# A change to a kernel

A Trainium2 kernel in Tile for eight cores. Each change is traced through the code before it is run; then its result is given, and at the end why.

## The reference

~~~python
import numpy as np
import jax
import jax.numpy as jnp
def _softmax(x, axis=-1):
    return jax.nn.softmax(x, axis=axis)
def _gelu(x):
    return jax.nn.gelu(x, approximate=True)
def _silu(x):
    return jax.nn.silu(x)
def _sigmoid(x):
    return jax.nn.sigmoid(x)
def _layernorm(x, axis=-1, eps=1e-05):
    m = jnp.mean(x, axis=axis, keepdims=True)
    v = jnp.var(x, axis=axis, keepdims=True)
    return (x - m) / jnp.sqrt(v + eps)
def _scatter_add(tgt, idx, src, axis=0):
    return tgt.at[idx].add(src)
def _segment_sum(src, seg, n):
    return jax.ops.segment_sum(src, seg, n)
kernel_name = 'mk_seq_postln_d1_jaxref_r8_bf8921'
def setup_float32(seed: int=0):
    np.random.seed(seed)
    _w = jnp.asarray
    def _L0_attn_setup():
        import jax, jax.numpy as jnp
        import numpy as np
        DIM = 128
        HEADS = 16
        DIM_HEAD = 64
        key = jax.random.key(0)
        ks = jax.random.split(key, 6)
        inner = HEADS * DIM_HEAD
        s = lambda fan_in: 1.0 / np.sqrt(fan_in)
        return {'x': jax.random.normal(ks[0], (4, 512, DIM), dtype=jnp.float32), 'W_qkv': jax.random.normal(ks[1], (DIM, inner * 3), dtype=jnp.float32) * s(DIM), 'W_f': jax.random.normal(ks[2], (DIM_HEAD, DIM_HEAD), dtype=jnp.float32) * s(DIM_HEAD), 'b_f': jax.random.normal(ks[3], (DIM_HEAD,), dtype=jnp.float32) * 0.01, 'W_out': jax.random.normal(ks[4], (inner, DIM), dtype=jnp.float32) * s(inner), 'b_out': jax.random.normal(ks[5], (DIM,), dtype=jnp.float32) * 0.01}
    _L0_attn_in = _L0_attn_setup()
    def _L0_ffn_setup():
        import jax, jax.numpy as jnp
        import numpy as np
        NUM_EXPERTS = 8
        TOP_K = 2
        key = jax.random.key(0)
        ks = jax.random.split(key, 6)
        B, S, D, F = (2, 256, 128, 512)
        E = NUM_EXPERTS
        sd = 1.0 / np.sqrt(D)
        sf = 1.0 / np.sqrt(F)
        return {'x': jax.random.normal(ks[0], (B, S, D), dtype=jnp.float32), 'gate_w': jax.random.normal(ks[1], (E, D), dtype=jnp.float32) * sd, 'w1': jax.random.uniform(ks[2], (F, E, D), dtype=jnp.float32, minval=-sd, maxval=sd), 'b1': jax.random.uniform(ks[3], (E, F), dtype=jnp.float32, minval=-sd, maxval=sd), 'w2': jax.random.uniform(ks[4], (D, E, F), dtype=jnp.float32, minval=-sf, maxval=sf), 'b2': jax.random.uniform(ks[5], (E, D), dtype=jnp.float32, minval=-sf, maxval=sf)}
    _L0_ffn_in = _L0_ffn_setup()
    _d = {'L0_attn_x': _L0_attn_in['x'], 'L0_attn_W_qkv': _L0_attn_in['W_qkv'], 'L0_attn_W_f': _L0_attn_in['W_f'], 'L0_attn_b_f': _L0_attn_in['b_f'], 'L0_attn_W_out': _L0_attn_in['W_out'], 'L0_attn_b_out': _L0_attn_in['b_out'], 'L0_ffn_gate_w': _L0_ffn_in['gate_w'], 'L0_ffn_w1': _L0_ffn_in['w1'], 'L0_ffn_b1': _L0_ffn_in['b1'], 'L0_ffn_w2': _L0_ffn_in['w2'], 'L0_ffn_b2': _L0_ffn_in['b2']}
    _x0 = _d['L0_attn_x']
    _d['L0_attn_x'] = jax.random.normal(jax.random.fold_in(jax.random.key(0), 1), (8, 512, 128), dtype=_x0.dtype)
    del _x0
    return _d
def reference_float32(L0_attn_x, L0_attn_W_qkv, L0_attn_W_f, L0_attn_b_f, L0_attn_W_out, L0_attn_b_out, L0_ffn_gate_w, L0_ffn_w1, L0_ffn_b1, L0_ffn_w2, L0_ffn_b2):
    def _L0_attn_ref(x, W_qkv, W_f, b_f, W_out, b_out):
        import jax, jax.numpy as jnp
        import numpy as np
        DIM = 128
        HEADS = 16
        DIM_HEAD = 64
        B, N, C = x.shape
        H, D = (HEADS, DIM_HEAD)
        qkv = x @ W_qkv
        q, k, v = jnp.split(qkv, 3, axis=-1)
        reshape = lambda t: t.reshape(B, N, H, D).transpose(0, 2, 1, 3)
        q, k, v = (reshape(q), reshape(k), reshape(v))
        fmap = lambda t: jax.nn.relu(t @ W_f + b_f)
        q = fmap(q)
        k = fmap(k)
        kv = jnp.einsum('bhnd,bhne->bhde', k, v)
        out = jnp.einsum('bhnd,bhde->bhne', q, kv)
        k_sum = k.sum(axis=2)
        normalizer = jnp.einsum('bhnd,bhd->bhn', q, k_sum)
        out = out / (normalizer[..., None] + 1e-06)
        out = out.transpose(0, 2, 1, 3).reshape(B, N, H * D)
        return out @ W_out + b_out
    def _L0_ffn_ref(x, gate_w, w1, b1, w2, b2):
        import jax, jax.numpy as jnp
        import numpy as np
        NUM_EXPERTS = 8
        TOP_K = 2
        logits = jnp.einsum('bsd,ed->bse', x, gate_w)
        probs = jax.nn.softmax(logits, axis=-1)
        topk_probs, topk_idx = jax.lax.top_k(probs, TOP_K)
        oh = jax.nn.one_hot(topk_idx, NUM_EXPERTS, dtype=x.dtype)
        h = jnp.einsum('bsd,fed,bske->bskf', x, w1, oh)
        h = h + jnp.take(b1, topk_idx, axis=0)
        h = jax.nn.gelu(h)
        y = jnp.einsum('bskf,def,bske->bskd', h, w2, oh)
        y = y + jnp.take(b2, topk_idx, axis=0)
        out = jnp.sum(y * topk_probs[..., None], axis=-2)
        return out
    x = L0_attn_x
    x = _layernorm(x + _L0_attn_ref(x, L0_attn_W_qkv, L0_attn_W_f, L0_attn_b_f, L0_attn_W_out, L0_attn_b_out), axis=-1)
    x = _layernorm(x + _L0_ffn_ref(x, L0_ffn_gate_w, L0_ffn_w1, L0_ffn_b1, L0_ffn_w2, L0_ffn_b2), axis=-1)
    return x
_drawn_inputs = setup_float32
def setup_float32(seed=0):
    import zlib
    import numpy as np
    out = dict(_drawn_inputs(seed))
    spreads = {}
    factors = {'L0_attn_b_f': 8.0, 'L0_attn_b_out': 4.464, 'L0_ffn_b1': 7.025, 'L0_ffn_b2': 4.959}
    for name, (base, spread) in spreads.items():
        noise = np.random.default_rng([zlib.crc32(name.encode()), seed]).standard_normal(out[name].shape)
        drawn = base * np.exp(spread * noise) if base else spread * noise
        out[name] = jnp.asarray(drawn.astype(out[name].dtype))
    for name, factor in factors.items():
        out[name] = (out[name] * factor).astype(out[name].dtype)
    return out
def setup_inputs():
    return {k: jnp.asarray(v).astype(jnp.bfloat16) for k, v in setup_float32(0).items()}
def reference(**inputs):
    out = reference_float32(**{k: v.astype(jnp.float32) for k, v in inputs.items()})
    return jax.tree.map(lambda v: v.astype(jnp.bfloat16), out)
~~~

## The kernel

This version passes the check below.

~~~python
import concourse.bass as bass
from concourse import mybir
from concourse.masks import make_identity
from collections import deque
from contextlib import ExitStack
F32 = mybir.dt.float32
BF = mybir.dt.bfloat16
A = mybir.ActivationFunctionType
ALU = mybir.AluOpType
AX = mybir.AxisListType
def input_shard_spec():
    return {"L0_attn_x": (("core_a", "core_b", "hbm"), None, None)}
def kernel(tc, ins, outs):
    nc = tc.nc
    x = ins["L0_attn_x"]
    wqkv = ins["L0_attn_W_qkv"]
    wf = ins["L0_attn_W_f"]
    bfv = ins["L0_attn_b_f"]
    wo = ins["L0_attn_W_out"]
    bo = ins["L0_attn_b_out"]
    gw = ins["L0_ffn_gate_w"]
    w1 = ins["L0_ffn_w1"]
    b1 = ins["L0_ffn_b1"]
    w2 = ins["L0_ffn_w2"]
    b2 = ins["L0_ffn_b2"]
    out = outs[0]
    ET = mybir.EngineType
    with ExitStack() as st:
        cp = st.enter_context(tc.sbuf_pool(name="const", bufs=1))
        wk = st.enter_context(tc.sbuf_pool(name="work", bufs=3))
        sm = st.enter_context(tc.sbuf_pool(name="small", bufs=2))
        pp = st.enter_context(tc.psum_pool(name="pp", bufs=1))
        bankA = [pp.tile([128, 1024], F32, name=f"ba{i}") for i in range(2)]
        bankB = [pp.tile([128, 512], F32, name=f"bb{i}") for i in range(4)]
        ring = {"a": 0, "b": 0}
        def C(shape, dt, name):
            return cp.tile(shape, dt, name=name)
        def PA():
            ring["a"] += 1
            return bankA[(ring["a"] - 1) % 2]
        def PB():
            ring["b"] += 1
            return bankB[(ring["b"] - 1) % 4]
        def T16(p, n):
            return p[:].bitcast(BF)[:, 0:n * 128].rearrange("p (t c) -> p t c", t=n)
        xtm = C([128, 4, 128], BF, "xtm")
        xT = C([128, 4, 128], BF, "xT")
        xTn = C([128, 4, 128], BF, "xTn")
        wqkT = C([128, 16, 128], BF, "wqkT")
        wf2 = C([128, 64], BF, "wf2")
        w1n = C([128, 4, 8, 128], BF, "w1n")
        w1s = C([128, 8, 4, 128], BF, "w1s")
        wv = C([128, 1024], BF, "wv")
        wos = C([128, 8, 128], BF, "wos")
        w2T = C([128, 32, 128], BF, "w2T")
        w1T = C([128, 4096], BF, "w1T")
        brep = C([128, 128], BF, "brep")
        nb = C([128, 64], BF, "nb")
        bx = C([128, 2], F32, "bx")
        b512 = C([128, 1], F32, "b512")
        borep = C([128, 128], BF, "borep")
        b2p = C([128, 128], BF, "b2p")
        bgp = C([128, 128], BF, "bgp")
        bgs = C([128, 128], BF, "bgs")
        gwT = C([128, 8], BF, "gwT")
        cst = C([128, 128], BF, "cst")
        ones = C([128, 1], BF, "ones")
        ident = C([128, 128], BF, "ident")
        warm = C([128, 8], F32, "warm")
        wrm = C([128, 128], BF, "wrm")
        sel = C([128, 2], F32, "sel")
        mh = C([128, 4], F32, "mh")
        rec = C([128, 64], BF, "rec")
        kvT = C([128, 8, 128], BF, "kvT")
        x1m = C([128, 4, 129], BF, "x1m")
        gatep = C([128, 4, 128], BF, "gatep")
        wqf = C([128, 2048], BF, "wqf")
        kp = C([128, 4, 1024], BF, "kp")
        qp = C([128, 8, 512], BF, "qp")
        qs = C([128, 8, 512], BF, "qs")
        Kd = C([128, 8, 2], BF, "Kd")
        gt = C([128, 1024], BF, "gt")
        rn = C([128, 64], F32, "rn")
        M = C([128, 8, 128], BF, "M")
        x1T = C([128, 4, 128], BF, "x1T")
        acc = C([128, 4, 128], F32, "acc")
        accb = C([128, 4, 128], F32, "accb")
        gate = C([128, 4, 8], F32, "gate")
        of = C([128, 4, 128], BF, "of")
        every = [C([64, 8, 2, 128], BF, f"every{h}") for h in range(4)]
        ms = st.enter_context(ExitStack())
        ms.enter_context(tc.manual_schedule(engines={ET.PE, ET.Activation, ET.DVE, ET.Pool, ET.SP}))
        nc.sync.dma_start(out=wqkT[:, 8:16, :], in_=wqkv[:, 1024:2048], transpose=True)
        nc.scalar.dma_start(out=wf2[:], in_=wf[:, :].unsqueeze(0).broadcast_to([2, 64, 64]))
        nc.scalar.dma_start(out=xtm[:], in_=x[0].rearrange("(p t) c -> p t c", t=4))
        nc.vector.memset(warm[:], 0.0)
        nc.scalar.activation(warm[:], warm[:], A.Gelu_apprx_tanh)
        nc.vector.memset(wrm[:], 0.0)
        nc.vector.memset(cst[:], 1.0 / 128)
        nc.vector.memset(ones[:], 1.0)
        nc.vector.memset(bgp[:], 0.0)
        nc.vector.memset(bgs[:], 0.0)
        nc.vector.memset(b2p[:], 0.0)
        nc.gpsimd.dma_start(out=brep[:], in_=bfv[:].unsqueeze(0).unsqueeze(0).broadcast_to([128, 2, 64]))
        make_identity(nc, ident[:])
        nc.gpsimd.dma_start(out=bgp[0:32, :], in_=b1[:, :].rearrange("e (t f) -> (e t) f", f=128))
        nc.gpsimd.dma_start(out=bgp[32:40, :], in_=gw[:, :])
        nc.gpsimd.dma_start(out=borep[:], in_=bo[:].unsqueeze(0).broadcast_to([128, 128]))
        nc.gpsimd.dma_start(out=b2p[0:8, :], in_=b2[:, :])
        nc.sync.dma_start(out=wqkT[:, 0:8, :], in_=wqkv[:, 0:1024], transpose=True)
        w1r = w1[:, :, :].rearrange("(t p) e d -> p t e d", p=128)
        for h in range(2):
            nc.sync.dma_start(out=w1n[:, :, 4 * h:4 * h + 4, :], in_=w1r[:, :, 4 * h:4 * h + 4, :])
        nc.sync.dma_start(out=wv[:], in_=wqkv[:, 2048:3072])
        nc.sync.dma_start(out=wos[:], in_=wo[:, :].rearrange("(j p) c -> p j c", p=128))
        nc.vector.memset(sel[:], 0.0)
        nc.vector.memset(sel[0:64, 0:1], 1.0)
        nc.vector.memset(sel[64:128, 1:2], 1.0)
        nc.vector.memset(mh[:], -0.5)
        nc.vector.memset(kvT[:], 0.0)
        nc.vector.memset(x1m[:], 1.0)
        nc.vector.memset(gatep[:], 0.0)
        pw = bankB[3]
        for i in range(27):
            nc.tensor.matmul(pw[:, 0:128], wrm[:], wrm[:], start=True, stop=True)
        wqf4 = wqf[:].rearrange("p (g j r d) -> p g r j d", g=2, r=2, d=64)
        def fold(g, dst):
            for b in range(8):
                for r in range(2):
                    rs = slice(64 * r, 64 * r + 64)
                    nc.tensor.matmul(dst[r][:, b * 64:(b + 1) * 64], wqkT[rs, g * 8 + b, :], wf2[rs, :], start=True, stop=True)
        pfk = [bankB[0], bankB[1]]
        fold(1, pfk)
        pbc = bankB[3]
        nc.tensor.matmul(pbc[:, 0:1], brep[:], cst[:, 0:1], start=True, stop=True)
        nc.vector.tensor_scalar(nb[:], brep[:, 0:64], -1.0, None, ALU.mult)
        pxt = T16(bankB[2], 4)
        for t in range(4):
            nc.tensor.transpose(pxt[:, t], xtm[:, t], ident[:])
        pfk4 = [p[:].rearrange("p (j d) -> p j d", j=8) for p in pfk]
        nc.scalar.activation(wqf4[:, 1, 0, 0:4], pfk4[0][:, 0:4], A.Copy)
        nc.scalar.activation(wqf4[:, 1, 0, 4:8], pfk4[0][:, 4:8], A.Copy)
        nc.vector.tensor_copy(wqf4[:, 1, 1, 0:4], pfk4[1][:, 0:4])
        for t in range(4):
            nc.tensor.matmul(pbc[:, 1:2], xtm[:, t], ones[:], start=(t == 0), stop=(t == 3))
        nc.vector.tensor_copy(bx[:], pbc[:, 0:2])
        bcol, xcol = bx[:, 0:1], bx[:, 1:2]
        nc.vector.tensor_copy(xT[:], pxt)
        nc.vector.tensor_copy(wqf4[:, 1, 1, 4:8], pfk4[1][:, 4:8])
        for m in range(2):
            nc.gpsimd.tensor_copy(
                xTn[:, 2 * m:2 * m + 2].rearrange("p o (r q) -> p o r q", r=2),
                xT[:, 2 * m:2 * m + 2].rearrange("p r (q o) -> p o r q", o=2))
        xT2 = xTn[:].rearrange("p t n -> p (t n)")
        nc.gpsimd.tensor_copy(bgs[0:32, :], bgp[0:32, :])
        nc.gpsimd.tensor_tensor(bgs[32:40, 1:128], bgp[32:40, 0:127], bgp[32:40, 127:128].broadcast_to([8, 127]), ALU.subtract)
        for i in range(4):
            nc.tensor.matmul(bankA[1][:, 0:128], wrm[:], wrm[:], start=True, stop=True)
        pfq = bankA[0]
        fold(0, [pfq[:, 0:512], pfq[:, 512:1024]])
        pfq4 = pfq[:].rearrange("p (r j d) -> p r j d", r=2, d=64)
        for hj in range(2):
            nc.scalar.activation(wqf4[:, 0, :, 4 * hj:4 * hj + 4], pfq4[:, :, 4 * hj:4 * hj + 4], A.Copy)
        nb8 = nb[:].unsqueeze(1).broadcast_to([128, 8, 64])
        def ksum(g, t):
            for j in range(4 * g, 4 * g + 4):
                nc.tensor.matmul(pks[:, 4 * j + t:4 * j + t + 1], kp[:, t, j * 128:(j + 1) * 128], ones[:], start=True, stop=True)
        def GT(g, *ts):
            for t in ts:
                nc.tensor.matmul(pG[g][:, 0:512], xtm[:, t], kp[:, t, g * 512:(g + 1) * 512], start=(t == 0), stop=(t == 3))
        def gt_ev(g):
            nc.vector.scalar_tensor_tensor(
                gt[:, g * 512:(g + 1) * 512].rearrange("p (h d) -> p h d", h=8), brep[:, 0:64].unsqueeze(1).broadcast_to([128, 8, 64]), xcol,
                pG[g][:].rearrange("p (h d) -> p h d", h=8), ALU.mult, ALU.add)
        def kq_k(i, b):
            g, t = divmod(i, 4)
            pk = bankB[b]
            nc.tensor.matmul(pk[:], xT[:, t], wqf[:, 1024 + g * 512:1024 + (g + 1) * 512], start=True, stop=True)
            nc.vector.tensor_tensor(
                kp[:, t, g * 512:(g + 1) * 512].rearrange("p (h d) -> p h d", h=8),
                pk[:].rearrange("p (h d) -> p h d", h=8), nb8, ALU.max)
        def kq_q(i):
            pq = bankA[(i + 1) % 2]
            for j in (2 * i, 2 * i + 1):
                nc.tensor.matmul(pq[:, 512 * (j % 2):512 * (j % 2) + 512], wqf[:, j * 128:(j + 1) * 128], xT2, start=True, stop=True)
            nc.scalar.activation(qp[:, 2 * i:2 * i + 2].rearrange("p j n -> p (j n)"), pq[:], A.Relu, bias=bcol)
        def dummy(n):
            for i in range(n):
                nc.tensor.matmul(bankA[1][:, 0:128], wrm[:], wrm[:], start=True, stop=True)
        pG = [bankB[3], bankB[1]]
        kq_k(0, 0)
        kq_k(1, 2)
        kq_k(2, 1)
        kq_q(0)
        kq_k(3, 0)
        kq_q(1)
        pbg = T16(bankB[3], 1)[:, 0]
        nc.tensor.transpose(pbg, bgs[:], ident[:])
        nc.vector.tensor_copy(w1s[:, :, :, 0:1].rearrange("p e t o -> p (e t o)"), pbg[:, 0:32])
        nc.vector.tensor_copy(gwT[:], pbg[:, 32:40])
        kq_k(4, 2)
        kq_k(5, 1)
        kq_q(2)
        GT(0, 0, 1)
        kq_k(6, 0)
        GT(0, 2)
        kq_k(7, 2)
        GT(0, 3)
        gt_ev(0)
        kq_q(3)
        pks = bankB[0][:, 0:32]
        for t in range(4):
            ksum(0, t)
        GT(1, 0, 1)
        for t in range(4):
            ksum(1, t)
        GT(1, 2, 3)
        w2f = w2[:, :, :].rearrange("d e f -> d (e f)")
        for q in range(4):
            e0_, e1_ = 2 * q, 2 * q + 2
            nc.gpsimd.tensor_tensor(
                w1s[:, e0_:e1_, :, 1:128].rearrange("p e t d -> p t e d"),
                w1n[:, :, e0_:e1_, 0:127],
                w1n[:, :, e0_:e1_, 127:128].broadcast_to([128, 4, 2, 127]),
                ALU.subtract,
            )
            nc.sync.dma_start(
                out=w1T[:, q * 1024:(q + 1) * 1024].rearrange("p (b f) -> p b f", f=128),
                in_=w1s[:, e0_:e1_].rearrange("p e t d -> p (e t d)"),
                transpose=True,
            )
            if q < 2:
                nc.sync.dma_start(out=w2T[:, q * 16:(q + 1) * 16, :], in_=w2f[:, q * 2048:(q + 1) * 2048], transpose=True)
        nc.vector.tensor_scalar(b512[:], bcol, 512.0, None, ALU.mult)
        ks1 = C([128, 8], F32, "ks1")
        nc.vector.reduce_sum(ks1[:], pks.rearrange("p (j t) -> p j t", t=4), axis=AX.X)
        nc.vector.scalar_tensor_tensor(
            Kd[:], ks1[:].unsqueeze(2).broadcast_to([128, 8, 2]), b512[:, 0:1],
            sel[:].unsqueeze(1).broadcast_to([128, 8, 2]), ALU.add, ALU.mult)
        ring["b"] = 2
        pkv = {}
        def kv_mm(g):
            pkv[g] = PB()
            for j in range(4):
                jj = 4 * g + j
                nc.tensor.matmul(pkv[g][:, j * 128:(j + 1) * 128], wv[:, jj * 128:(jj + 1) * 128], gt[:, jj * 128:(jj + 1) * 128], start=True, stop=True)
        def kv_ev(g):
            p3 = pkv[g][:].rearrange("p (j d) -> p j d", j=4)
            sl = slice(4 * g, 4 * g + 4)
            nc.scalar.activation(kvT[0:64, sl, 0:64], p3[0:64, :, 0:64], A.Copy)
            nc.scalar.activation(kvT[64:128, sl, 64:128], p3[64:128, :, 64:128], A.Copy)
        Mf = M[:].rearrange("p j c -> p (j c)")
        def M_mm(g):
            p = bankA[g]
            for j in range(4):
                jj = 4 * g + j
                nc.tensor.matmul(p[:, j * 128:(j + 1) * 128], kvT[:, jj], wos[:, jj], start=True, stop=True)
            nc.scalar.activation(Mf[:, g * 512:(g + 1) * 512], p[:, 0:512], A.Copy)
        def norm(ts):
            n0, n1 = 16 * ts[0], 16 * ts[-1] + 16
            pn = PB()
            for t in ts:
                for j in range(8):
                    c = 16 * t - n0 + 2 * j
                    nc.tensor.matmul(pn[:, c:c + 2], qp[:, j, t * 128:(t + 1) * 128], Kd[:, j], start=True, stop=True)
            def ev():
                nc.vector.tensor_scalar_add(rn[:, n0:n1], pn[:, 0:n1 - n0], 1e-6)
                with nc.allow_low_precision(reason="bf16 matmul operand"):
                    nc.vector.reciprocal(rec[:, n0:n1], rn[:, n0:n1])
            return ev
        pf = [None] * 4
        def bcast(t):
            p = T16(PB(), 8)
            for j in range(8):
                for r in range(2):
                    c = t * 16 + 2 * j + r
                    nc.tensor.transpose(p[64 * r:64 * r + 64, j], rec[:, c:c + 1].broadcast_to([128, 64]), ident[:])
            tok = slice(t * 128, (t + 1) * 128)
            return lambda: nc.vector.tensor_tensor(qs[:, :, tok], qp[:, :, t * 128:(t + 1) * 128], p, ALU.mult)
        def final(t):
            p = PA() if t < 2 else PB()
            o = p[:, 0:128]
            pf[t] = o
            nc.tensor.matmul(o, xT2[:, t * 128:(t + 1) * 128], ident[:], start=True, stop=False)
            nc.tensor.matmul(o, cst[:], borep[:], start=False, stop=False)
            for j in range(8):
                nc.tensor.matmul(o, qs[:, j, t * 128:(t + 1) * 128], M[:, j], start=False, stop=(j == 7))
        mvs = {}
        def bn(key, src):
            bst = sm.tile([128, 6], F32, name="bst")
            nc.vector.bn_stats(bst[:], src)
            mvs[key] = bst
        def agg(key):
            bst = mvs.pop(key)
            mv = sm.tile([128, 2], F32, name="mv")
            ve = sm.tile([128, 1], F32, name="ve")
            rstd = sm.tile([128, 1], F32, name="rstd")
            nc.vector.bn_aggr(mv[:], bst[:])
            nc.vector.tensor_scalar_add(ve[:], mv[:, 1:2], 1e-5)
            nc.gpsimd.tensor_tensor(rstd[:], ve[:], mh[:, 0:1], ALU.pow)
            mvs[key] = (mv, rstd)
        def stats(key, src):
            bn(key, src)
            agg(key)
        def apply1(t):
            mv, rstd = mvs.pop(("a", t))
            nc.vector.tensor_scalar(x1m[:, t, 1:129], pf[t], mv[:, 0:1], rstd[:, 0:1], ALU.subtract, ALU.mult)
        pts = {}
        def trP(t):
            pts[t] = pt = T16(PB(), 1)[:, 0]
            nc.tensor.transpose(pt, x1m[:, t, 0:128], ident[:])
        def trC(t):
            nc.vector.tensor_copy(x1T[:, t], pts.pop(t))
        def tr(t):
            trP(t)
            trC(t)
        kv_mm(0)
        kv_ev(0)
        n0 = norm([0])
        gt_ev(1)
        n0()
        norm([1, 2, 3])()
        kv_mm(1)
        kv_ev(1)
        m0 = bcast(0)
        M_mm(0)
        M_mm(1)
        m0()
        bcast(1)()
        m2 = bcast(2)
        ring["a"] = 0
        final(0)
        m2()
        bn(("a", 0), pf[0])
        m3 = bcast(3)
        final(1)
        agg(("a", 0))
        m3()
        final(2)
        bn(("a", 1), pf[1])
        apply1(0)
        agg(("a", 1))
        final(3)
        tr(0)
        bn(("a", 2), pf[2])
        rt = {}
        def logits(hf):
            rt[hf] = pl = PB()
            for tt in range(2):
                nc.tensor.matmul(pl[:, tt * 8:(tt + 1) * 8], x1T[:, 2 * hf + tt], gwT[:], start=True, stop=True)
        def router(hf):
            ts = slice(2 * hf, 2 * hf + 2)
            S = [128, 2, 8]
            mx, z, mk, th, den, dr, ex = (sm.tile(S, F32, name=n) for n in ("mx", "z", "mk", "th", "den", "dr", "ex"))
            sme = sm.tile([128, 2], F32, name="sme")
            smr = sm.tile([128, 2], F32, name="smr")
            pl3 = rt[hf][:, 0:16].rearrange("p (t e) -> p t e", t=2)
            def s0():
                for tt in range(2):
                    nc.vector.max(mx[:, tt], pl3[:, tt])
            def s1():
                nc.vector.tensor_tensor(z[:], pl3, mx[:, :, 0:1].broadcast_to(S), ALU.subtract)
                nc.vector.tensor_tensor(mk[:], pl3, mx[:, :, 1:2].broadcast_to(S), ALU.is_ge)
                nc.scalar.activation(th[:], z[:], A.Tanh, scale=0.5)
            def s2():
                nc.vector.tensor_scalar(den[:], th[:], -1.0, 1.0, ALU.mult, ALU.add)
            def s3():
                nc.vector.reciprocal(dr[:], den[:])
            def s4():
                nc.vector.scalar_tensor_tensor(ex[:], th[:], 1.0, dr[:], ALU.add, ALU.mult)
            def s5():
                nc.vector.reduce_sum(sme[:], ex[:], axis=AX.X)
            def s6():
                nc.vector.reciprocal(smr[:], sme[:])
            def s7():
                for tt in range(2):
                    nc.vector.scalar_tensor_tensor(gate[:, 2 * hf + tt], ex[:, tt], smr[:, tt:tt + 1], mk[:, tt], ALU.mult, ALU.mult)
                nc.gpsimd.tensor_copy(gatep[:, ts, 0:8], gate[:, ts])
            return [s0, s1, s2, s3, s4, s5, s6, s7]
        gTs = C([128, 4, 128], BF, "gTs")
        b2s = {}
        pgts = {}
        def b2T(hf):
            pgts[hf] = pgt = T16(PB(), 2)
            for tt in range(2):
                nc.tensor.transpose(pgt[:, tt], gatep[:, 2 * hf + tt], ident[:])
        def b2C(hf):
            nc.vector.tensor_copy(gTs[:, 2 * hf:2 * hf + 2], pgts.pop(hf))
        def b2M(t):
            b2s[t] = PB()
            nc.tensor.matmul(b2s[t][:, 0:128], gTs[:, t], b2p[:], start=True, stop=True)
            if t % 2:
                nc.scalar.activation(accb[:, t], b2s.pop(t)[:, 0:128], A.Copy)
        outv = out[:, :, :].rearrange("b (q o m r) c -> q b m o (r c)", o=2, m=2, r=2)
        hs_, hTs, ys = {}, {}, {}
        def H(s):
            t, ep = divmod(s, 4)
            p = PA()
            for r in range(2):
                for ft in range(4):
                    i = (2 * ep + r) * 4 + ft
                    nc.tensor.matmul(p[:, (r * 4 + ft) * 128:(r * 4 + ft + 1) * 128], w1T[:, i * 128:(i + 1) * 128], x1T[:, t], start=True, stop=True)
            hs_[s] = p
        def G(s):
            hT = wk.tile([128, 8, 128], BF, name="hT")
            nc.scalar.activation(hT[:].rearrange("p f n -> p (f n)"), hs_.pop(s)[:], A.Gelu_apprx_tanh)
            hTs[s] = hT
        def Y(s):
            t, ep = divmod(s, 4)
            hT = hTs.pop(s)
            y = PB()
            ys[s] = [y[:, 0:128], y[:, 128:256] if s < 15 else PB()[:, 0:128]]
            for r in range(2):
                for ft in range(4):
                    nc.tensor.matmul(ys[s][r], hT[:, r * 4 + ft, :], w2T[:, (2 * ep + r) * 4 + ft, :], start=(ft == 0), stop=(ft == 3))
        fill = deque()
        def filler():
            for _ in range(2 if len(fill) > 4 else 1):
                if fill:
                    fill.popleft()()
        def AC(s):
            t, ep = divmod(s, 4)
            y = ys.pop(s)
            for r in range(2):
                e = 2 * ep + r
                a_ = (acc, accb)[r][:, t]
                if e == 1 and t % 2 == 0:
                    nc.vector.tensor_scalar(a_, y[r], gate[:, t, e:e + 1], None, ALU.mult)
                else:
                    in1 = x1m[:, t, 1:129] if e == 0 else a_
                    nc.vector.scalar_tensor_tensor(a_, y[r], gate[:, t, e:e + 1], in1, ALU.mult, ALU.add)
                filler()
        def ln2_steps(t):
            key = ("b", t)
            st_ = {}
            def add():
                nc.vector.tensor_tensor(acc[:, t], acc[:, t], accb[:, t], ALU.add)
            def ag():
                bst = mvs[key]
                st_["mv"] = mv = sm.tile([128, 2], F32, name="mv")
                nc.vector.bn_aggr(mv[:], bst[:])
            def pw_():
                mv = st_["mv"]
                ve = sm.tile([128, 1], F32, name="ve")
                rstd = sm.tile([128, 1], F32, name="rstd")
                nc.vector.tensor_scalar_add(ve[:], mv[:, 1:2], 1e-5)
                nc.gpsimd.tensor_tensor(rstd[:], ve[:], mh[:, 0:1], ALU.pow)
                mvs[key] = (mv, rstd)
            def ap():
                LN2(t)
                send(t)
            skip = [lambda: None] * (2 if t < 3 else 0)
            return [add, lambda: bn(key, acc[:, t]), ag, pw_] + skip + [ap]
        def LN2(t):
            mv, rstd = mvs.pop(("b", t))
            nc.vector.tensor_scalar(of[:, t], acc[:, t], mv[:, 0:1], rstd[:, 0:1], ALU.subtract, ALU.mult)
        H(0)
        G(0)
        apply1(1)
        agg(("a", 2))
        trP(1)
        bn(("a", 3), pf[3])
        trC(1)
        agg(("a", 3))
        H(1)
        G(1)
        ring["b"] = 0
        logits(0)
        r0 = router(0)
        r0[0]()
        r0[1]()
        apply1(2)
        trP(2)
        r0[2]()
        r0[3]()
        trC(2)
        r0[4]()
        r0[5]()
        apply1(3)
        r0[6]()
        r0[7]()
        H(2)
        G(2)
        Y(0)
        AC(0)
        H(3)
        G(3)
        trP(3)
        fill.append(lambda: trC(3))
        Y(1)
        AC(1)
        H(4)
        G(4)
        Y(2)
        AC(2)
        b2T(0)
        fill.append(lambda: b2C(0))
        H(5)
        G(5)
        Y(3)
        AC(3)
        cc = st.enter_context(tc.collective(replica_groups=[list(range(8))], shared_outs=[ev[:] for ev in every], sems=4))
        def send(t):
            inc = 0
            for r in range(2):
                inc += cc.remote_dma_broadcast_einops(every[t][:, :, r], of[64 * r:64 * r + 64, t], remote_sem=cc.sems[t], repeat="R p f -> S p R f")
            cc.wait_inc(cc.sems[t], inc, acquire=[every[t][:]])
            nc.sync.dma_start(out=outv[:, :, t // 2, t % 2], in_=every[t][:].rearrange("q b r c -> q b (r c)"))
        def b2add(t):
            nc.vector.tensor_tensor(accb[:, t], accb[:, t], b2s.pop(t)[:, 0:128], ALU.add)
        for s in range(4, 16):
            if s + 2 < 16:
                H(s + 2)
                G(s + 2)
            if s == 4:
                b2M(1)
            if s == 5:
                b2M(0)
                fill.append(lambda: b2add(0))
                logits(1)
                fill.extend(router(1))
            if s == 8:
                b2T(1)
                fill.appendleft(lambda: b2C(1))
            Y(s)
            if s in (10, 11):
                b2M(s - 8)
            if s == 10:
                fill.append(lambda: b2add(2))
            if s == 15:
                fill.clear()
            AC(s)
            if s == 5:
                fill.extend(ln2_steps(0))
            if s in (7, 11):
                fill.extend(ln2_steps(s // 4))
        for f in ln2_steps(3):
            f()
~~~

## The check

Each version is built for the chip and then run in the instruction-level simulator with its race detector on. The run must end, and the outputs must be finite and agree with the reference within bounds. A version can fail by a data race, a semaphore race, a deadlock, NaN or inf, wrong values, a read of memory that it has not written, or a refusal by the build. The simulator fills memory that was never written with NaN and refuses most reads of bytes that still belong to an earlier tile. Tile gives a tile its slot at its first write; tiles of one tag take their slots in the order in which the code first writes them, while other ready work may be reordered; a deadlock over slots is found when the kernel is built.

## Change 1, to the kernel above

~~~diff
--- before.py
+++ after.py
@@ -322,8 +322,8 @@
         norm([1, 2, 3])()
         kv_mm(1)
         kv_ev(1)
+        M_mm(0)
         m0 = bcast(0)
-        M_mm(0)
         M_mm(1)
         m0()
         bcast(1)()
@@ -337,12 +337,14 @@
         agg(("a", 0))
         m3()
         final(2)
+        apply1(0)
+        trP(0)
         bn(("a", 1), pf[1])
-        apply1(0)
+        final(3)
+        trC(0)
         agg(("a", 1))
-        final(3)
-        tr(0)
         bn(("a", 2), pf[2])
+        agg(("a", 2))
         rt = {}
         def logits(hf):
             rt[hf] = pl = PB()
@@ -389,7 +391,7 @@
         def b2M(t):
             b2s[t] = PB()
             nc.tensor.matmul(b2s[t][:, 0:128], gTs[:, t], b2p[:], start=True, stop=True)
-            if t % 2:
+            if t == 3:
                 nc.scalar.activation(accb[:, t], b2s.pop(t)[:, 0:128], A.Copy)
         outv = out[:, :, :].rearrange("b (q o m r) c -> q b m o (r c)", o=2, m=2, r=2)
         hs_, hTs, ys = {}, {}, {}
@@ -418,13 +420,19 @@
             for _ in range(2 if len(fill) > 4 else 1):
                 if fill:
                     fill.popleft()()
+        def b2add(t):
+            if t in b2s:
+                nc.vector.tensor_tensor(accb[:, t], accb[:, t], b2s.pop(t)[:, 0:128], ALU.add)
         def AC(s):
             t, ep = divmod(s, 4)
             y = ys.pop(s)
+            if ep == 3:
+                b2add(t)
+                nc.vector.tensor_tensor(acc[:, t], acc[:, t], accb[:, t], ALU.add)
             for r in range(2):
                 e = 2 * ep + r
-                a_ = (acc, accb)[r][:, t]
-                if e == 1 and t % 2 == 0:
+                a_ = (acc, accb)[r if ep < 3 else 0][:, t]
+                if e == 1 and t < 3:
                     nc.vector.tensor_scalar(a_, y[r], gate[:, t, e:e + 1], None, ALU.mult)
                 else:
                     in1 = x1m[:, t, 1:129] if e == 0 else a_
@@ -433,8 +441,6 @@
         def ln2_steps(t):
             key = ("b", t)
             st_ = {}
-            def add():
-                nc.vector.tensor_tensor(acc[:, t], acc[:, t], accb[:, t], ALU.add)
             def ag():
                 bst = mvs[key]
                 st_["mv"] = mv = sm.tile([128, 2], F32, name="mv")
@@ -450,14 +456,13 @@
                 LN2(t)
                 send(t)
             skip = [lambda: None] * (2 if t < 3 else 0)
-            return [add, lambda: bn(key, acc[:, t]), ag, pw_] + skip + [ap]
+            return [lambda: bn(key, acc[:, t]), ag, pw_] + skip + [ap]
         def LN2(t):
             mv, rstd = mvs.pop(("b", t))
             nc.vector.tensor_scalar(of[:, t], acc[:, t], mv[:, 0:1], rstd[:, 0:1], ALU.subtract, ALU.mult)
         H(0)
         G(0)
         apply1(1)
-        agg(("a", 2))
         trP(1)
         bn(("a", 3), pf[3])
         trC(1)
@@ -467,34 +472,33 @@
         ring["b"] = 0
         logits(0)
         r0 = router(0)
-        r0[0]()
-        r0[1]()
+        for f in r0[0:3]:
+            f()
         apply1(2)
-        trP(2)
-        r0[2]()
         r0[3]()
-        trC(2)
         r0[4]()
-        r0[5]()
         apply1(3)
-        r0[6]()
-        r0[7]()
+        for f in r0[5:]:
+            f()
+        ring["b"] = 2
         H(2)
         G(2)
         Y(0)
         AC(0)
         H(3)
         G(3)
+        trP(2)
+        fill.append(lambda: trC(2))
+        Y(1)
+        AC(1)
         trP(3)
         fill.append(lambda: trC(3))
-        Y(1)
-        AC(1)
         H(4)
         G(4)
         Y(2)
         AC(2)
         b2T(0)
-        fill.append(lambda: b2C(0))
+        b2C(0)
         H(5)
         G(5)
         Y(3)
@@ -506,33 +510,30 @@
                 inc += cc.remote_dma_broadcast_einops(every[t][:, :, r], of[64 * r:64 * r + 64, t], remote_sem=cc.sems[t], repeat="R p f -> S p R f")
             cc.wait_inc(cc.sems[t], inc, acquire=[every[t][:]])
             nc.sync.dma_start(out=outv[:, :, t // 2, t % 2], in_=every[t][:].rearrange("q b r c -> q b (r c)"))
-        def b2add(t):
-            nc.vector.tensor_tensor(accb[:, t], accb[:, t], b2s.pop(t)[:, 0:128], ALU.add)
         for s in range(4, 16):
             if s + 2 < 16:
                 H(s + 2)
                 G(s + 2)
             if s == 4:
-                b2M(1)
-            if s == 5:
-                b2M(0)
-                fill.append(lambda: b2add(0))
                 logits(1)
                 fill.extend(router(1))
+            if s in (5, 6):
+                b2M(s - 5)
+                fill.append(lambda t=s - 5: b2add(t))
             if s == 8:
                 b2T(1)
                 fill.appendleft(lambda: b2C(1))
             Y(s)
-            if s in (10, 11):
-                b2M(s - 8)
+            if s == 9:
+                b2M(2)
+                fill.append(lambda: b2add(2))
             if s == 10:
-                fill.append(lambda: b2add(2))
+                b2M(3)
             if s == 15:
-                fill.clear()
+                while fill:
+                    fill.popleft()()
             AC(s)
-            if s == 5:
-                fill.extend(ln2_steps(0))
-            if s in (7, 11):
+            if s % 4 == 3 and s < 15:
                 fill.extend(ln2_steps(s // 4))
         for f in ln2_steps(3):
             f()
~~~

### Trace

1. The hunks in diff order.
 - `M_mm(0)` moves ahead of `bcast(0)`; it touches bankA[0].
 - `apply1(0)` and `trP(0)` move ahead of `final(3)`, and `agg(("a", 2))` moves up. This touches ring "b" and the `mv`, `ve`, `rstd` and `bst` slots.
 - `b2M` now copies into `accb` only for t == 3.
 - `b2add` is defined earlier and gains a guard on `b2s`.
 - `AC` merges acc and accb at ep == 3.
 - `ln2_steps` loses its `add`.
 - The router steps are regrouped, and `trP(2)` and `trP(3)` come later.
 - A `ring["b"] = 2` appears before `H(2)`, and `b2C(0)` is issued directly.
 - In the loop, `logits(1)`, the `b2M` calls and the `fill` draining shift.
 - The condition that queues `ln2_steps` becomes `s % 4 == 3 and s < 15`.

2. `M_mm(0)` ahead of `bcast(0)`: does it read `kvT` before it is complete? It needs `kvT[:, 0:4]`, written by `kv_ev(0)` well before. It takes bankA[0], whose last user, `kq_q(3)` (index 4 % 2 = 0), was evacuated to `qp` earlier in the code. No fault: reader and writer share the tile, so Tile orders them.

3. Small slots: each tag has two buffers, so could a third `mv` wait on a reader that comes later? The sequence is mv0 at `agg(("a", 0))`, its reader `apply1(0)` after `final(2)`, mv1 at `agg(("a", 1))`, and mv2 at `agg(("a", 2))` in mv0's slot. mv0's last reader now precedes that write. mv3 takes mv1's slot after `apply1(1)`. For `bst`, bst2 reuses bst0, read by `agg(("a", 0))`, and bst3 reuses bst1, read by `agg(("a", 1))`. At most two are live, so no cycle arises.

4. Ring "b": which bank does each `PB()` return? `ring["b"] = 2` before `kv_mm(0)` gives bank 2. Then `norm([0])` gets 3, `norm([1, 2, 3])` 0, `kv_mm(1)` 1, `bcast(0)` 2, `bcast(1)` 3, `bcast(2)` 0, `bcast(3)` 1 and `final(2)` 2. Now `trP(0)` gets 3, so `final(3)` gets 0 (before the change it got 3). `trP(1)` gets 1. Then the unchanged `ring["b"] = 0` sends `logits(0)` to bank 0.

5. Is `pf[3]`, columns 0:128 of bank 0, still needed when `logits(0)` writes columns 0:16? `bn(("a", 3), pf[3])` precedes it and sees good data. `apply1(3)` comes after `logits(0)` and reads `pf[3]` through `x1m[:, t, 1:129], pf[t]`. By then columns 0:16 hold logits for both token tiles, since those matmuls use `start=True`, which overwrites as the Trainium skill's PSUM page says of `first_mm`. Both accesses are through the same tile object, so they are ordered: this is no race. `x1m[:, 3, 1:17]` becomes normalised logits, finite but wrong in 16 of 128 channels of token tile 3.

6. Later banks: with `ring["b"] = 2`, `Y(0)` gets 2, whose `pf[2]` was read by `apply1(2)`. `trP(2)` gets 3, `Y(1)` 0, `trP(3)` 1, `Y(2)` 2, `b2T(0)` 3, `Y(3)` 0, `logits(1)` 1, `Y(4)` 2. `trC(2)` is popped in `AC(1)`'s first filler and `trC(3)` in `AC(2)`'s first, ahead of `H(8)` and `H(12)` and ahead of `logits(1)`. These reuses hold.

7. The accumulation for t = 0: AC(0) starts acc from `x1m` and `accb` by `tensor_scalar` on e == 1. AC(1) and AC(2) add to both. AC(3) has ep == 3, calls `b2add(0)`, and `b2s` holds no key 0 yet, because `b2M(0)` is issued only at loop trip s == 5. The merge runs without b2. The later queued `b2add(0)` writes `accb[:, 0]`, which nothing merges afterwards. Token tile 0 would lack its bias.

8. Who finishes token tile 0? `AC(3)` stands before the loop, which is `for s in range(4, 16)`. The old loop had `if s == 5: fill.extend(ln2_steps(0))`. The new condition is `if s % 4 == 3 and s < 15: fill.extend(ln2_steps(s // 4))`. Trip s = 4 gives remainder 0, nothing. Trip s = 7 queues `ln2_steps(1)`. Trip s = 11 queues `ln2_steps(2)`. Trip s = 15 is excluded, and the tail calls `ln2_steps(3)`. The value s = 3 is never reached in the loop, and no other line calls `ln2_steps(0)`.

9. Consequence: `LN2(0)` and `send(0)` are reached only through `ap` inside `ln2_steps(0)`. So `of[:, 0]` is not written, no broadcast into `every[0]` is issued, and the `nc.sync.dma_start(out=outv[:, :, t // 2, t % 2]...` with t = 0 is never emitted. The slices written to `out` are (m, o) = (0, 1), (1, 0) and (1, 1); (0, 0) has no other writer. That quarter of the output keeps the simulator's fill, NaN.

10. Could a hang come first? The removed `wait_inc` on `cc.sems[0]` leaves with its broadcasts, identically on all cores, so no core waits for an increment nobody sends. The remaining `send` calls pair each increment with its own `cc.sems[t]`. How the builder treats an unused `every[0]` in `shared_outs` is not printed, so no refusal rests on it.

11. Remaining places: s == 9 issues `b2M(2)` after `b2T(1)` at s == 8, and `b2C(1)` is at the head of `fill`, run in AC(8). `b2M(3)` at s == 10 writes `accb[:, 3]` before AC(12) accumulates there. New operands are DVE reads with at most one PSUM input each, which is legal.

12. Weighing: three faults are certain on every schedule: the logits over `pf[3]`, the lost b2 on tile 0, and the output quarter never stored. The first two give finite errors. The last leaves NaN in the output, and finiteness fails ahead of any comparison. The forecast is NaN in the output.

Verdict before the run: it produces NaN or inf (chance of passing: 2 in 100).

### Result

The version gave wrong values.

~~~text
AssertionError: relative error 5.627520e-01 > 2e-2
assert 0.5627520187540653 < 0.02
~~~

## Trying a fix

Steps 5, 7, 8 and 9 found the faults. The error 5.627520e-01 against 2e-2 is likely the never-stored quarter, left finite (about 0.5 alone), plus the overwritten `pf[3]`. Once `ln2_steps(0)` is queued, the lost `b2` would show too, so all three places are mended.

~~~diff
--- before.py
+++ after.py
@@ -470,5 +470,5 @@
         H(1)
         G(1)
-        ring["b"] = 0
+        ring["b"] = 3
         logits(0)
         r0 = router(0)
@@ -503,5 +503,7 @@
         G(5)
         Y(3)
+        b2M(0)
         AC(3)
+        fill.extend(ln2_steps(0))
         cc = st.enter_context(tc.collective(replica_groups=[list(range(8))], shared_outs=[ev[:] for ev in every], sems=4))
         def send(t):
@@ -518,7 +520,7 @@
                 logits(1)
                 fill.extend(router(1))
-            if s in (5, 6):
-                b2M(s - 5)
-                fill.append(lambda t=s - 5: b2add(t))
+            if s == 6:
+                b2M(1)
+                fill.append(lambda: b2add(1))
             if s == 8:
                 b2T(1)
~~~

`logits(0)` takes bank 3, free after `trC(0)`. `b2M(0)` takes bank 1 and `AC(3)` consumes it before its merge. The shifted ring puts `logits(1)` on bank 2, and its two readers run by `AC(5)`, ahead of `Y(6)`. The 14 queued steps finish the router in `AC(7)`, before `b2T(1)`. `send(0)` now comes in `AC(5)`, with its own buffer and semaphore. The main remaining risk is a collective rule met by that earlier send. Chance of passing: 90 in 100.

The patched version passed the check.

The run confirms the three hunks together, not each alone; the patched version was not run on a chip. They cure the faults: the logits leave the bank of `pf[3]`, tile 0 gets its bias before the merge, and its quarter is sent. Given up is the later, queued `b2add(0)`, which now runs inside `AC(3)`. Another place to mend was a spare bankB[1] for `logits(0)`. The shares of the error remain likely only.

## Why change 1 failed

Ordered accesses do not preserve a value: a tile taken from a hand-reset ring stays live until its last read. The code's ring and the Trainium skill's PSUM page, on the overwrite by `start=True`, decide this for `pf[3]`. For the quarter the printed code decides alone: the re-keyed condition never meets s = 3, so nothing calls `ln2_steps(0)`, and `send(0)` and its store are never issued. Before the change, `final(3)` held bankB[3], `s == 5` called `ln2_steps(0)`, and its `add` came after the queued bias. A chip would be wrong too.

The trace in hindsight. Steps 4, 5, 7, 8 and all of 9 but its last sentence hold on recount. Step 1 misreads one move: `apply1(0)` already stood ahead of `final(3)`, so of those two only `trP(0)` crosses it, while `apply1(0)` moves ahead of `bn(("a", 1), pf[1])`; nothing later rests on this. Step 9's last sentence fails: "That quarter of the output keeps the simulator's fill, NaN." It carried the fill of never-written memory over to the output tensor without support. The run reached a finite relative error, and that decides for this buffer.

Step 12 then ranked the fault of unsupported kind over the one whose kind was fixed. Step 5 had called its damage "finite but wrong in 16 of 128 channels of token tile 3", which needs no assumption about fill. Step 12 also counted the lost b2 among faults giving finite errors, but tile 0 was never sent, so it could not show.

The patched version has none of the three faults.

To carry over. When a call keyed to a loop trip is re-keyed, list the trips the loop reaches. When a ring allocation moves, recount every bank up to the last read of each live tile, the manual ring resets included.
